# A change to a kernel

A Trainium2 kernel in raw Bass. Each change is traced through the code before it is run; then its result is given, and at the end why.

## The inputs

From the reference program:

~~~python
kernel_name = 'mk_adaln_attn_ffn_d1_seqx_r4_e42df1'
~~~

The reference program's inputs, by name, type and shape:

~~~text
x: float32 [32, 64, 1024]
itok_B_0_15: int32 [32]
itok_B_1_14: int32 [32]
L0_cond_weights: float32 [16, 64, 64]
L0_attn_Wq: float32 [1024, 1024]
L0_attn_Wk: float32 [1024, 1024]
L0_attn_Wv: float32 [1024, 1024]
L0_attn_Wo: float32 [1024, 1024]
L0_cond2_weight: float32 [16, 1024, 1024]
L0_ffn_gate_w: float32 [1025, 3]
L0_ffn_gate_b: float32 [3]
L0_ffn_w1: float32 [3, 1024, 1024]
L0_ffn_b1: float32 [3, 1024]
L0_ffn_w2: float32 [3, 1024, 1024]
L0_ffn_b2: float32 [3, 1024]
~~~

## The kernel

This version passes the check below. Parts that the changes do not touch are left out, as marked.

~~~python
from contextlib import ExitStack
import numpy as np
import concourse.bass as bass
from concourse import mybir
F32 = mybir.dt.float32
F32R = mybir.dt.float32r
I32 = mybir.dt.int32
ALU = mybir.AluOpType
ACT = mybir.ActivationFunctionType
AX = mybir.AxisListType
P = 128
B, T, D = 32, 64, 1024
HEADS, DH = 16, 64
NE = 3
BT = 512
BB = BT // T
NBLK = B * T // BT
NC = D // P
NP = BT // P
# ... lines 20 to 37 stand in the diff
USE_IT = tuple(u + NF // 2 + NC // 2 for u in USE_SLABS)
R_SHIFT, R_PICK, R_COEF, R_STEPS = 9, 21, 33, 44
SPAN0 = 4
C_ID, C_TWO, C_SEL, C_MASK, C_ROT, C_ONE, C_EIGHT, C_FROM, C_TO = 0, 128, 192, 320, 448, 512, 516, 520, 528
C_END = C_TO + BB
def shape_constants():
# ... lines 44 to 52 left out
    plus, minus = np.cos(angle) + np.sin(angle), np.cos(angle) - np.sin(angle)
    c[:, C_ROT:C_ROT + T] = np.concatenate([plus, minus, plus, minus])
    c[:, C_ONE] = 1.0
    c[:, C_EIGHT:C_EIGHT + 4] = tok[:, None] % 4 == np.arange(4)[None, :]
    c[:, C_FROM:C_FROM + BB] = BB - np.arange(BB)
# ... lines 58 to 64 stand in the diff
        snap = (lambda v: v) if fixed else eng.snap
        self.i, self.last = i, last
        self.pos = snap(i * POS_ALL + POS_IT)
        self.fills = [snap(i * FILLS + FILLS0[s]) for s in (0, 3)]
        self.use = [snap(i * USE_IT[j] + USE0[j]) for j in range(2)]
        self.batch = snap(i * BB)
        self.slab = snap(i * NC + NC)
        self.act = snap(i * (NE * NC))
        self.f0 = POS_FLAST if last else POS_F
        self.fuse = (0, 0) if last else USE_SLABS
    def filled(self, off):
        return self.fills[off % RING == 3] + (off // RING + 1)
def build(nc, x_pairs, x_cols, ids_mix, ids_adapter, mix_w, wq, wk, wv, wo, adapter_w, gate_w,
          gate_last, gate_b, w1, b1, w2, b2, consts, out):
    ctx = ExitStack()
    with ctx:
        def sb(name, shape, dt=F32):
            return ctx.enter_context(nc.sbuf_tensor(name, shape, dt))
        def sem(name):
            return ctx.enter_context(nc.semaphore(name))
# ... lines 85 to 90 stand in the diff
        ot_hi = sb("ot_hi", [P, NC, BT], F32R)
        ot_lo = sb("ot_lo", [P, NC, BT], F32R)
        yy = sb("yy", [P, NC, BB, 2, T], F32R)
        xT = sb("xT", [P, NC, BT])
        scratch = sb("scratch", [P, 4 * D])
        x_nat = scratch[:, :].rearrange("p (n d) -> p n d", n=NP)
# ... lines 97 to 104 left out
        mix = qk_land[:, 1].rearrange("p c h u i -> p (c h u i)")[:, 0:NP * P].rearrange("p (n k) -> p n k", n=NP)
# ... lines 106 to 126 left out
        idm = sb("idm", [1, B], I32)
        ida = sb("ida", [1, B], I32)
# ... lines 129 to 146 left out
        banks = ctx.enter_context(nc.psum_tensor("banks", [P, 8, 512], F32))
        GB = [0, 1]
# ... lines 149 to 155 stand in the diff
            return banks[:, pair[0]:pair[1] + 1, :].rearrange("p a (n h t) -> p (a n) h t", n=2, h=2)
# ... lines 157 to 166 stand in the diff
        w_lo = sem("w_lo")
        x_hi, x_lo = sem("x_hi"), sem("x_lo")
        mixw_hi, mixw_lo = sem("mixw_hi"), sem("mixw_lo")
        gwr_hi, gwr_lo = sem("gwr_hi"), sem("gwr_lo")
        mixed = sem("mixed")
        h_hi, h_lo = sem("h_hi"), sem("h_lo")
        gemm_done = sem("gemm_done")
        drained = [sem("drained0"), sem("drained1")]
# ... lines 175 to 180 left out
        pv_done, o_hi, o_lo = sem("pv_done"), sem("o_hi"), sem("o_lo")
        x1_hi, x1_lo = sem("x1_hi"), sem("x1_lo")
        y_copied, abs_summed = sem("y_copied"), sem("abs_summed")
        yt_done, y_hi, y_lo = sem("yt_done"), sem("y_hi"), sem("y_lo")
        lt_done, lt_copied = sem("lt_done"), sem("lt_copied")
        router_mm, router_exp, picked_mm = sem("router_mm"), sem("router_exp"), sem("picked_mm")
        r_step = sem("r_step")
        coef_ready, coef_spread = sem("coef_ready"), sem("coef_spread")
        spans_ready = sem("spans_ready")
        act_scaled, act_hi, act_lo = sem("act_scaled"), sem("act_hi"), sem("act_lo")
        bias_added = sem("bias_added")
        out_stored = [sem("out_stored0"), sem("out_stored1")]
# ... lines 193 to 198 stand in the diff
            first = eng.value_load(spans[0:1, 0, bass.ds(e, 1)], min_val=0, max_val=BB - SPAN0)
            size = eng.value_load(spans[0:1, 1, bass.ds(e, 1)], min_val=SPAN0, max_val=BB)
# ... lines 201 to 205 left out
        def _(sp):
            def fill(pos, s, src):
                sp.wait_ge(w_hi, pos + 1)
                sp.wait_ge(w_lo, pos + 1)
                sp.dma_start(raw[:, s, :], src).then_inc(raw_ready[s], 16)
# ... lines 211 to 230 stand in the diff
            sp.dma_start(gw_last[:, :], gate_last.to_broadcast((P, NE))).then_inc(const_landed, 16)
            sp.dma_start(gb[:, :], gate_b.to_broadcast((P, NE))).then_inc(const_landed, 16)
            sp.dma_start(b1_t[:, :, :], b1).then_inc(const_landed, 16)
            sp.dma_start(b2_t[:, :, :], b2).then_inc(const_landed, 16)
            with sp.Fori(0, NC) as m:
                for j in range(2):
                    sp.wait_ge(w_hi, m * SLAB0 + (j + 1))
                    if j == 1:
# ... lines 239 to 252 stand in the diff
                k = Counts(sp, i, last)
                if not last:
# ... lines 255 to 271 stand in the diff
                            for s in range(RING):
                                fill(k.pos + (g * RING + (k.f0 + (e * 2 + j) * NC + s)), s,
                                     w[g * RING + (e * NC + s), :, :])
                if not last:
                    with sp.If(i < NBLK - 2):
                        sp.wait_ge(act_lo, k.act + NE * NC)
# ... lines 278 to 291 stand in the diff
                even, odd = qk_land[:, j, :, :, 0, :], qk_land[:, j, :, :, 1, :]
                pool.wait_ge(qk_landed[j], slab * 16 + 16)
                pool.wait_ge(w_hi, pos + 1)
# ... lines 295 to 318 left out
            def iteration(i, last):
                k = Counts(pool, i, last)
# ... lines 321 to 327 stand in the diff
                    softmax(k.slab + (NC - 1))
                    zero_mix()
                for n in range(NC):
                    use = k.fuse[n % 2] + NF // 2 - NC // 2 + n // 2
                    done = k.use[n % 2] + (use + 2)
                    if not last:
                        done = pool.snap(done)
# ... lines 335 to 347 left out
        def _(pe):
# ... lines 349 to 352 left out
            def wait_piece(pos):
                pe.wait_ge(w_hi, pos + (1 + RING))
                pe.wait_ge(w_lo, pos + (1 + RING))
# ... lines 356 to 361 left out
            def chunks(s, bank, src, cs, ready=None, span=(0, BB)):
# ... lines 363 to 365 left out
                for c in cs:
                    if ready is not None:
                        ready_hi, ready_lo, base = ready
                        pe.wait_ge(ready_hi, base + (c + 1))
                        pe.wait_ge(ready_lo, base + (c + 1))
                    w = slice(c * P, c * P + P)
                    hi, lo = moving(src, c, span)
                    mm = three(dst, w_hi_t[:, s, w], w_lo_t[:, s, w], hi, lo, c == 0, c == NC - 1)
                return mm
            def gemm(pos, s, bank, use, src, ready=None, n=1, span=(0, BB)):
# ... lines 376 to 387 stand in the diff
                    for p in range(NP):
                        w = slice(p * P, p * P + P)
                        mm = three(banks[:, MB[c % 4], w], ha_hi[:, c, w], ha_lo[:, c, w],
                                   mix_hi[:, p, :], mix_lo[:, p, :], True, True)
                    mm.then_inc(mixed, 1)
            def turn_probs(slab):
                pe.wait_ge(sm_probs, slab + 1)
                pe.wait_ge(v_hi, slab + 1)
                pe.wait_ge(v_lo, slab + 1)
                for h in range(2):
                    for p in range(NP):
                        mm = pe.transpose(banks[:, TB[h], p * P:p * P + P], probs[:, h, p, :], ident)
                    mm.then_inc(pt_done, 1)
            def outputs(slab, pair):
# ... lines 402 to 409 left out
            def turn_values(copied):
                pe.wait_ge(drained[0], copied)
                for p in range(NP):
                    w = slice(p * P, p * P + P)
                    mm = pe.transpose(banks[:, TB[0], w], vT[:, w], ident)
                mm.then_inc(vt_done, 1)
            def scores(slab):
                pe.wait_ge(qk_hi, slab * 2 + 2)
                pe.wait_ge(qk_lo, slab * 2 + 2)
                for p in range(NP):
                    for h in range(2):
                        w, r = slice(p * P, p * P + P), slice(h * DH, h * DH + DH)
# ... lines 422 to 443 stand in the diff
                    wait_turned(k, b - 1)
                for c in range(NC):
                    mm = pe.matmul(banks[:, TB[1], c * T:c * T + T], y_nat[:, c * P:c * P + P],
                                   cst[:, C_TWO:C_TWO + T], start=True, stop=True)
                mm.then_inc(yt_done, 1)
            def wait_turned(k, b):
# ... lines 450 to 457 stand in the diff
                gemm(pos, 0, 0, m * 2, "ha", (h_hi, h_lo, 0) if first else None)
                gemm(pos + 1, 1, 1, m, "ha")
                if not first:
                    turn_probs(m - 1)
                gemm(pos + 2, 2, 0, m * 2 + 1, "ha", n=2)
                if not first:
# ... lines 464 to 469 stand in the diff
            pe.wait_ge(gwr_lo, 1)
# ... lines 471 to 473 left out
            for n in range(2):
                wait_piece(POS_O0 + n)
                pe.wait_ge(drained[n], USE_SLABS[n] + 1)
                chunks(n, GB[n], "ot", range(NC - 1), (o_hi, o_lo, 0) if n == 0 else None)
            turn_probs(NC - 1)
# ... lines 479 to 513 stand in the diff
            def expert_piece(k, f, g, ready=None, span=(0, BB)):
                src = "ha" if f // NC % 2 else "yy"
                gemm(k.pos + (g * RING + (k.f0 + f)), f % RING, f % 2,
                     k.use[f % 2] + (g * 2 + (k.fuse[f % 2] + f // 2)), src, ready, 1, span)
# ... lines 518 to 523 stand in the diff
                for c in range(NC):
                    for u in range(2):
                        mm = pe.matmul(dst, gw_two[:, c, :], yy[:, c, :, u, :],
                                       start=(c == 0 and u == 0), stop=(c == NC - 1 and u == 1))
                mm.then_inc(lt_done, 1)
                expert_piece(k, 0, 0)
                pe.wait_ge(abs_summed, k.batch + BB)
# ... lines 531 to 575 left out
                    for_span(pe, k, e, pieces)
# ... lines 577 to 595 stand in the diff
        @block.scalar
        def _(act):
            def copy(dst, src):
                return act.activation(dst, src, ACT.Copy)
            def split(pos, s, filled, n=1):
                act.wait_ge(raw_ready[s], filled * 16)
                if not (isinstance(pos, int) and pos < RING):
# ... lines 603 to 616 stand in the diff
                act.wait_ge(drained[j], rotated)
                copy(qk_hi_t[:, j, :], rot[:, j, :]).then_inc(qk_hi, 1)
            def exp(slab):
                act.wait_ge(sm_shift, slab + 1)
                act.activation(probs, probs, ACT.Exp).then_inc(sm_exp, 1)
            def probs_hi(slab):
                for h in range(2):
                    act.wait_ge(pt_done, slab * 2 + (h + 1))
                    copy(pt_hi_t[:, h, :], banks[:, TB[h], :]).then_inc(pt_hi, 1)
            def copy_values(done):
                act.wait_ge(gemm_done, done)
                copy(vT, banks[:, GB[0], :]).then_inc(drained[0], 1)
            def values_hi(slab):
                act.wait_ge(vt_done, slab + 1)
                copy(v_hi_t[:, :, :].rearrange("p n k -> p (n k)"), banks[:, TB[0], :]).then_inc(v_hi, 1)
            def out_hi(slab, m, pair):
                act.wait_ge(pv_done, slab + 1)
                for h in range(2):
                    r = slice(h * DH, h * DH + DH)
                    ins = copy(ot_hi[r, m, :].rearrange("p (n t) -> p n t", n=NP), o_banks(pair)[r, :, h, :])
                ins.then_inc(o_hi, 1)
# ... lines 638 to 646 stand in the diff
                yt = banks[:, TB[1], :].rearrange("p (c t) -> p c t", c=NC)
                copy(yy[:, :, b, 0, :], yt).then_inc(y_hi, 1)
                for u, t in enumerate((slice(VISION, T), slice(0, VISION))):
                    ins = act.activation(junk[:, :, t], yt[:, :, t], ACT.Abs, accum_out=abs_sum_t[:, u, b:b + 1])
                ins.then_inc(abs_summed, 1)
            act.sem_inc(w_hi, RING)
            def plain_slab(m, first):
# ... lines 654 to 662 left out
                if not first:
                    out_hi(m - 1, m - 1, YB)
# ... lines 665 to 673 stand in the diff
            plain_slab(0, True)
            with act.Fori(1, NC) as m:
                plain_slab(m, False)
            exp(NC - 1)
            split(POS_O0 + 2, 2, FILLS0[2] - 1)
# ... lines 679 to 693 stand in the diff
                    split(k.pos + (g * RING + off), off % RING, k.filled(off) + g)
                def activate(e, f, g, func):
                    act.wait_ge(gemm_done, k.pos + (g * RING + (k.f0 + f + 1)))
                    act.activation(act_t[:, f % 2, :], banks[:, GB[f % 2], :], func,
                                   bias=b1_t[:, e, bass.ds(g * RING + f % NC, 1)])\
                        .then_inc(drained[f % 2], 1)
                def scaled_hi(e, m, g):
# ... lines 701 to 707 stand in the diff
                act.wait_ge(lt_done, k.i + 1)
                copy(l_two[:, :], banks[0:8, YB[0], :]).then_inc(lt_copied, 1)
# ... lines 710 to 742 left out
            def iteration(i, last):
                k = Counts(act, i, last)
# ... lines 745 to 768 stand in the diff
                            rotated_hi(slab, 0, k.use[0] + (2 * m + 2))
                        elif piece == "k":
                            ahead(off)
                            rotated_hi(slab, 1, k.use[1] + (m + 2))
# ... lines 773 to 801 stand in the diff
        @block.vector
        def _(dve):
            def minus(dst, src, hi):
                return dve.tensor_tensor(dst, src, hi.bitcast(F32), ALU.subtract)
            def lo_piece(pos, s, n=1):
                dve.wait_ge(w_hi, pos + (1 + RING))
                minus(w_lo_t[:, s, :], raw[:, s, :], w_hi_t[:, s, :]).then_inc(w_lo, n)
# ... lines 809 to 812 left out
            def split_x(blk):
                for p in range(NP):
                    w = slice(p * P, p * P + P)
                    dve.wait_ge(x_hi, blk * NP + (p + 1))
                    minus(ha_lo[:, :, w], x_nat[:, p, :].rearrange("p (c d) -> p c d", c=NC),
# ... lines 818 to 825 stand in the diff
                dve.wait_ge(gemm_done, done)
                dve.tensor_tensor(rot[:, j, :].rearrange("p (b t) -> p b t", b=BB),
                                  banks[:, GB[j], :].rearrange("p (b t) -> p b t", b=BB), rot_f, ALU.mult)\
                    .then_inc(drained[j], 1)
            def rotated_lo(slab, j, rotated):
                dve.wait_ge(qk_hi, slab * 2 + (j + 1))
                dve.wait_ge(drained[j], rotated)
                minus(qk_lo_t[:, j, :], rot[:, j, :], qk_hi_t[:, j, :]).then_inc(qk_lo, 1)
# ... lines 834 to 842 left out
            def softmax_sum(slab):
                dve.wait_ge(sm_exp, slab + 1)
                dve.tensor_reduce(row_sum[:, :], pr, AX.X, ALU.add).then_inc(sm_sum, 1)
                dve.wait_ge(sm_sum, slab + 1)
                dve.reciprocal(row_inv[:, :], row_sum[:, :]).then_inc(sm_inv, 1)
            def probs_lo(slab):
                for h in range(2):
                    dve.wait_ge(pt_hi, slab * 2 + (h + 1))
                    minus(pt_lo_t[:, h, :], banks[:, TB[h], :], pt_hi_t[:, h, :]).then_inc(pt_lo, 1)
            def values_lo(slab):
                dve.wait_ge(v_hi, slab + 1)
                minus(v_lo_t[:, :, :].rearrange("p n k -> p (n k)"), banks[:, TB[0], :],
                      v_hi_t[:, :, :].rearrange("p n k -> p (n k)")).then_inc(v_lo, 1)
            def out_lo(slab, m, pair):
                dve.wait_ge(o_hi, slab + 1)
                for h in range(2):
                    r = slice(h * DH, h * DH + DH)
                    ins = minus(ot_lo[r, m, :].rearrange("p (n t) -> p n t", n=NP), o_banks(pair)[r, :, h, :],
                                ot_hi[r, m, :].rearrange("p (n t) -> p n t", n=NP))
                ins.then_inc(o_lo, 1)
            def turned_y(k, b):
                dve.wait_ge(y_hi, k.batch + (b + 1))
                dve.wait_ge(abs_summed, k.batch + (b + 1))
                minus(yy[:, :, b, 1, :], banks[:, TB[1], :].rearrange("p (c t) -> p c t", c=NC),
                      yy[:, :, b, 0, :]).then_inc(y_lo, 1)
# ... lines 868 to 953 left out
            def plain_slab(m, first):
# ... lines 955 to 966 left out
                lo_piece(m * SLAB0 + (SLAB0 + 1), 1)
# ... lines 968 to 976 stand in the diff
            plain_slab(0, True)
            with dve.Fori(1, NC) as m:
                plain_slab(m, False)
            softmax_sum(NC - 1)
# ... lines 981 to 1001 stand in the diff
                    lo_piece(k.pos + (g * RING + off), off % RING)
                def scale(e, f, g=0):
                    if e * NC + f % NC > 1:
                        dve.wait_ge(act_lo, k.act + (g * RING + (e * NC + f % NC - 1)))
                    dve.wait_ge(drained[f % 2], k.use[f % 2] + (g * 2 + (k.fuse[f % 2] + f // 2 + 2)))
# ... lines 1007 to 1071 left out
            def iteration(i, last):
                k = Counts(dve, i, last)
# ... lines 1074 to 1091 stand in the diff
                                softmax_sum(slab - 1)
                            rotate(0, k.pos + (off + 1))
                            rotated_lo(slab, 0, k.use[0] + (2 * m + 2))
                        elif piece == "k":
                            rotate(1, k.pos + (off + 1))
# ... lines 1097 to 1119 stand in the diff
def kernel(**inputs):
    import concourse.bacc as _bacc
# ... lines 1122 to 1156 left out
~~~

## The check

Each version is built for the chip and then run in the instruction-level simulator with its race detector on. The run must end, and the outputs must be finite and agree with the reference within bounds. A version can fail by a data race, a semaphore race, a deadlock, NaN or inf, wrong values, a read of memory that it has not written, or a refusal by the build. The simulator fills memory that was never written with NaN and refuses most reads of bytes that still belong to an earlier tile. The race detector takes semaphore waits and drains, with what follows from them, as order. Queue order serves between TensorE's matmuls and transposes, except in the row-tile case below; on another engine it does not order a compute instruction's write after an earlier compute instruction's read, whatever the distance. It also counts as data races, when nothing orders them, two engines on one PSUM bank and 32-partition quadrant, reads included; two matmuls from different row tiles of one tiling mode into one bank and quadrant; and two Pool instructions in which different Q7 cores both read or both write the same 16 partitions, the cores being counted from each operand's start partition. A wait on an engine's compute instruction covers its earlier compute instructions. Most reads of SBUF or PSUM bytes last written under another tensor's name are refused, padding included.

## Change 1, to the kernel above

~~~diff
--- before.py
+++ after.py
@@ -20,18 +20,25 @@
 RING = 4
 GC = 8
 VISION = int(T * 0.3)
+WARM = 13
 WOVEN = ["q", 0, 1, "k", 2, 3, "v", 4, 5, 6, 7]
 NW = len(WOVEN)
-LAST = ["q", 0, 1, "k", 2, 3, 4, 5, 6, 7, "v"]
+NWOVEN = 6
+PLAIN = ["q", "k", "v"]
+FIRST = BB - NWOVEN
+WO = [("o", 0), ("o", 1)]
+for _c in range(NC):
+    WO += [(b, _c) for b in range(FIRST)] + ([("o", _c + 2)] if _c + 2 < NC else [])
+NWO = len(WO)
 SLAB0 = RING
 POS_O0 = NC * SLAB0
-POS_IT = POS_O0 + NC
+POS_IT = POS_O0 + NWO
 NF = NE * 2 * NC
-POS_F = NC * NW
-POS_FLAST = BB * NC
+POS_F = NWOVEN * NW + (NC - NWOVEN) * len(PLAIN)
+POS_FLAST = NWOVEN * NC
 POS_O = POS_F + NF
-POS_ALL = POS_O + NC
-FILLS0 = (NC + NC // RING,) * 3 + (NC // RING,)
+POS_ALL = POS_O + NWO
+FILLS0 = (NC + NWO // RING,) * 3 + (NWO // RING,)
 FILLS = POS_ALL // RING
 USE_SLABS = (2 * NC, NC)
 USE0 = tuple(u + NC // 2 for u in USE_SLABS)
@@ -58,7 +65,9 @@
     c[:, C_TO:C_TO + BB] = 1 + np.arange(BB)
     return c
 def order(m):
-    return WOVEN if m < NC - 1 else LAST
+    return WOVEN if m < NWOVEN else PLAIN
+def slab_pos(m):
+    return min(m, NWOVEN) * NW + max(m - NWOVEN, 0) * len(PLAIN)
 class Counts:
     def __init__(self, eng, i, last):
         fixed = isinstance(i, int)
@@ -85,6 +94,7 @@
         raw = sb("raw", [P, RING, D])
         w_hi_t = sb("w_hi_t", [P, RING, D], F32R)
         w_lo_t = sb("w_lo_t", [P, RING, D], F32R)
+        warm = raw[:, RING - 1, 0:BT]
         qk_land = sb("qk_land", [P, 2, NC, 2, 2, 32])
         ha_hi = sb("ha_hi", [P, NC, BT], F32R)
         ha_lo = sb("ha_lo", [P, NC, BT], F32R)
@@ -149,7 +159,7 @@
         YB = [2, 3]
         TB = [4, 5]
         SB = [6, 7]
-        MB = TB + SB
+        MB = GB + [TB[0], YB[1]]
         CB = [SB[0], SB[1], YB[0]]
         ident = cst[:, C_ID:C_ID + P]
         def o_banks(pair):
@@ -157,10 +167,11 @@
         const_landed = sem("const_landed")
         ids_landed = sem("ids_landed")
         mix_zeroed = sem("mix_zeroed")
+        warm_zeroed = sem("warm_zeroed")
         gw_zeroed = sem("gw_zeroed")
         raw_ready = [sem(f"raw_ready{s}") for s in range(RING)]
         qk_landed = [sem("q_landed"), sem("k_landed")]
-        x_landed = sem("x_landed")
+        x_landed = [sem("x_landed0"), sem("x_landed1")]
         mix_landed = sem("mix_landed")
         xT_landed = [sem("xT_landed0"), sem("xT_landed1")]
         w_hi = sem("w_hi")
@@ -193,6 +204,15 @@
         block = ctx.enter_context(nc.Block())
         N_CONST = 7
         HC = NC // 2
+        def load_mix(eng, blk, zeroed):
+            eng.wait_ge(mix_zeroed, zeroed)
+            for b in range(BB):
+                a = eng.value_load(idm[0:1, bass.ds(blk * BB + b, 1)], min_val=0, max_val=15)
+                h = b % 2
+                eng.dma_start(mix[h * T:h * T + T, b // 2, h * T:h * T + T], mix_w[a, :, :])\
+                   .then_inc(mix_landed, 16)
+        def out_banks(m):
+            return YB if m >= NWOVEN else SB
         def adapter_banks(k, b):
             return ((YB, SB)[b % 2], 2) if k.last else (YB, 1)
         def for_span(eng, k, e, body):
@@ -211,20 +231,17 @@
             def land(m, js=(0, 1)):
                 for j, w in [(j, (wq, wk)[j]) for j in js]:
                     sp.dma_start(qk_land[:, j], w[m, :, :]).then_inc(qk_landed[j], 16)
-            def load_mix(blk, zeroed):
-                sp.wait_ge(mix_zeroed, zeroed)
-                for b in range(BB):
-                    a = sp.value_load(idm[0:1, bass.ds(blk * BB + b, 1)], min_val=0, max_val=15)
-                    h = b % 2
-                    sp.dma_start(mix[h * T:h * T + T, b // 2, h * T:h * T + T], mix_w[a, :, :])\
-                      .then_inc(mix_landed, 16)
+            def load_tokens(blk):
+                for h in range(2):
+                    p = slice(h * NP // 2, (h + 1) * NP // 2)
+                    sp.dma_start(x_nat[:, p, :], x_pairs[blk, :, p, :]).then_inc(x_landed[h], 16)
             def load_x(blk, zeroed):
-                sp.dma_start(x_nat, x_pairs[blk, :, :, :]).then_inc(x_landed, 16)
-                load_mix(blk, zeroed)
+                load_tokens(blk)
+                load_mix(sp, blk, zeroed)
             sp.dma_start(idm[:, :], ids_mix).then_inc(ids_landed, 16)
-            sp.dma_start(x_nat, x_pairs[0, :, :, :]).then_inc(x_landed, 16)
+            load_tokens(0)
             sp.wait_ge(ids_landed, 16)
-            load_mix(0, 1)
+            load_mix(sp, 0, 1)
             sp.dma_start(ida[:, :], ids_adapter).then_inc(const_landed, 16)
             sp.dma_start(cst[:, :], consts).then_inc(const_landed, 16)
             sp.dma_start(gw[:, :, :], gate_w).then_inc(const_landed, 16)
@@ -239,14 +256,18 @@
                         sp.wait_ge(mixw_lo, 1)
                     land(m, (j,))
                 fill(m * SLAB0 + 2, 2, wv[m, :, :])
-            for n in range(6):
-                fill(POS_O0 + n, n % RING, wo[n, :, :])
+            def fill_wo(pos0, js, blk):
+                ids = [sp.value_load(ida[0:1, bass.ds(blk * BB + b, 1)], min_val=0, max_val=15)
+                       for b in range(FIRST)]
+                for j in js:
+                    b, c = WO[j]
+                    fill(pos0 + j, j % RING, wo[c, :, :] if b == "o" else adapter_w[ids[b] * NC + c, :, :])
+            sp.wait_ge(const_landed, 16 * N_CONST)
+            fill_wo(POS_O0, range(6), 0)
             sp.wait_ge(pt_done, 2 * NC)
             sp.wait_ge(vt_done, NC)
             load_x(1, 2)
-            for n in range(6, NC):
-                fill(POS_O0 + n, n % RING, wo[n, :, :])
-            sp.wait_ge(const_landed, 16 * N_CONST)
+            fill_wo(POS_O0, range(6, NWO), 0)
             def iteration(i, last):
                 if not last:
                     mixw = sp.snap(i + 2)
@@ -255,17 +276,26 @@
                     land(0, (0,))
                     sp.wait_ge(mixw_lo, mixw)
                     land(0, (1,))
-                for b in range(BB):
-                    a = sp.value_load(ida[0:1, bass.ds(i * BB + b, 1)], min_val=0, max_val=15)
-                    for w, piece in enumerate(range(NC) if last else order(b)):
-                        off = b * (NC if last else NW) + w
-                        if piece == "v":
-                            fill(k.pos + off, off % RING, wv[b, :, :])
-                            if b < NC - 1:
-                                sp.wait_ge(w_hi, k.pos + (b * NW + WOVEN.index("k") + 1 + RING))
-                                land(b + 1)
-                        elif isinstance(piece, int):
-                            fill(k.pos + off, off % RING, adapter_w[a * NC + piece, :, :])
+                def adapters(b):
+                    return sp.value_load(ida[0:1, bass.ds(i * BB + b, 1)], min_val=0, max_val=15) * NC
+                if last:
+                    for b in range(FIRST, BB):
+                        a = adapters(b)
+                        for c in range(NC):
+                            off = (b - FIRST) * NC + c
+                            fill(k.pos + off, off % RING, adapter_w[a + c, :, :])
+                else:
+                    for m in range(NC):
+                        a = adapters(m + FIRST) if m < NWOVEN else None
+                        for w, piece in enumerate(order(m)):
+                            off = slab_pos(m) + w
+                            if piece == "v":
+                                fill(k.pos + off, off % RING, wv[m, :, :])
+                                if m < NC - 1:
+                                    sp.wait_ge(w_hi, k.pos + (slab_pos(m) + order(m).index("k") + 1 + RING))
+                                    land(m + 1)
+                            elif isinstance(piece, int):
+                                fill(k.pos + off, off % RING, adapter_w[a + piece, :, :])
                 for e in range(NE):
                     for j, w in enumerate((w1, w2)):
                         with sp.Fori(0, NC // RING) as g:
@@ -278,14 +308,14 @@
                         blk = nc.s_assert_within(i + 2, 2, NBLK - 1, skip_runtime_bounds_check_because=
                                                  "the branch is taken only where i + 2 is a block")
                         load_x(blk, i + 3)
-                    for n in range(NC):
-                        fill(k.pos + (POS_O + n), n % RING, wo[n, :, :])
+                    fill_wo(k.pos + POS_O, range(NWO), i + 1)
             with sp.Fori(0, NBLK - 1) as i:
                 iteration(i, False)
             iteration(NBLK - 1, True)
         @block.gpsimd
         def _(pool):
             pool.memset(mix, 0.0).then_inc(mix_zeroed, 1)
+            pool.memset(warm, 0.0).then_inc(warm_zeroed, 1)
             pool.memset(gw_two[:, :, :].bitcast(F32), 0.0).then_inc(gw_zeroed, 1)
             def take(j, slab, pos, s):
                 r = raw[:, s, :].rearrange("p (c h u i) -> p c h u i", c=NC, h=2, u=2)
@@ -321,7 +351,7 @@
                 if not last:
                     for m in range(NC):
                         for j, what in enumerate("qk"):
-                            off = m * NW + order(m).index(what)
+                            off = slab_pos(m) + order(m).index(what)
                             take(j, k.slab + m, k.pos + off, off % RING)
                         if m > 0:
                             softmax(k.slab + (m - 1))
@@ -376,12 +406,12 @@
                 wait_piece(pos)
                 pe.wait_ge(drained[bank], use + 1)
                 chunks(s, GB[bank], src, range(NC), ready, span).then_inc(gemm_done, n)
-            def mix_tokens(blk):
+            def mix_tokens(blk, cs=range(NC)):
                 pe.wait_ge(mixw_hi, blk + 1)
                 pe.wait_ge(mixw_lo, blk + 1)
                 pe.wait_ge(x_hi, blk * NP + NP)
                 pe.wait_ge(x_lo, blk * NP + NP)
-                for c in range(NC):
+                for c in cs:
                     if c >= len(MB):
                         pe.wait_ge(h_hi, blk * NC + (c - 3))
                         pe.wait_ge(h_lo, blk * NC + (c - 3))
@@ -422,22 +452,23 @@
                         mm = three(banks[:, SB[h], w], qk_hi_t[r, 0, w], qk_lo_t[r, 0, w],
                                    qk_hi_t[r, 1, w], qk_lo_t[r, 1, w], True, True)
                 mm.then_inc(score_done, 1)
-            def adapter_piece(k, b, c, off):
-                wait_piece(k.pos + off)
+            def adapter_piece(pos, s, batch, b, c, pair):
+                wait_piece(pos)
                 if b == 0:
-                    pe.wait_ge(x1_hi, k.batch + (c + 1))
-                    pe.wait_ge(x1_lo, k.batch + (c + 1))
-                pair, lag = adapter_banks(k, b)
-                if c == 0 and b >= lag:
-                    pe.wait_ge(y_copied, k.batch + (b - lag + 1))
+                    pe.wait_ge(x1_hi, batch + (c + 1))
+                    pe.wait_ge(x1_lo, batch + (c + 1))
                 still = yy[:, c, b, :, :].rearrange("p u t -> p (u t)")
                 for half in range(2):
                     w = slice(half * 512, half * 512 + 512)
-                    pe.matmul(banks[:, pair[half], :], still, w_hi_t[:, off % RING, w],
-                              start=(c == 0), stop=False)
-                    mm = pe.matmul(banks[:, pair[half], :], still, w_lo_t[:, off % RING, w],
+                    pe.matmul(banks[:, pair[half], :], still, w_hi_t[:, s, w], start=(c == 0), stop=False)
+                    mm = pe.matmul(banks[:, pair[half], :], still, w_lo_t[:, s, w],
                                    start=False, stop=(c == NC - 1))
                 mm.then_inc(gemm_done, 1)
+            def next_adapter(k, b, c, off):
+                pair, lag = adapter_banks(k, b)
+                if c == 0:
+                    pe.wait_ge(y_copied, k.batch + (b - lag + 1))
+                adapter_piece(k.pos + off, off % RING, k.batch, b, c, pair)
             def turn_y(k, b):
                 pe.wait_ge(y_copied, k.batch + (b + 1))
                 if b > 0:
@@ -450,8 +481,13 @@
                 pe.wait_ge(y_hi, k.batch + (b + 1))
                 pe.wait_ge(y_lo, k.batch + (b + 1))
                 pe.wait_ge(abs_summed, k.batch + (b + 1))
-            def project(pos0, use, n, ready=None):
-                gemm(pos0 + n, n % RING, n % 2, use[n % 2] + n // 2, "ot", ready)
+            def project(pos0, use, batch, js):
+                for j in js:
+                    b, c = WO[j]
+                    if b == "o":
+                        gemm(pos0 + j, j % RING, c % 2, use[c % 2] + c // 2, "ot")
+                    else:
+                        adapter_piece(pos0 + j, j % RING, batch, b, c, (YB, SB)[b])
             ones = cst[:, C_ONE:C_ONE + 1].to_broadcast((P, P))
             def plain_slab(m, first):
                 pos = m * SLAB0
@@ -464,6 +500,9 @@
                     outputs(m - 1, YB)
                 turn_values(m * 2 + 3)
                 scores(m)
+            pe.wait_ge(warm_zeroed, 1)
+            for _ in range(WARM):
+                pe.matmul(banks[:, GB[0], :], warm[:, 0:P], warm, start=True, stop=True)
             mix_tokens(0)
             pe.wait_ge(const_landed, 16 * N_CONST)
             pe.wait_ge(gwr_hi, 1)
@@ -479,35 +518,36 @@
             outputs(NC - 1, YB)
             for n in range(2):
                 chunks(n, GB[n], "ot", [NC - 1], (o_hi, o_lo, 0)).then_inc(gemm_done, 1)
-            for n in range(2, NC):
-                project(POS_O0, USE_SLABS, n)
+            project(POS_O0, USE_SLABS, 0, range(2, NWO))
             def woven_slab(k, m):
                 slab = k.slab + m
                 for w, piece in enumerate(order(m)):
-                    off = m * NW + w
+                    off = slab_pos(m) + w
                     if piece == "q":
                         gemm(k.pos + off, off % RING, 0, k.use[0] + 2 * m, "ha",
                              (h_hi, h_lo, k.batch + NC) if m == 0 else None)
                     elif piece == "k":
                         gemm(k.pos + off, off % RING, 1, k.use[1] + m, "ha")
                         if m > 0:
-                            if m > 1:
-                                wait_turned(k, m - 2)
+                            wait_turned(k, min(m, BB - 1))
                             turn_probs(slab - 1)
                     elif piece == "v":
                         gemm(k.pos + off, off % RING, 0, k.use[0] + (2 * m + 1), "ha")
+                        if m == NWOVEN:
+                            pe.wait_ge(y_copied, k.batch + BB)
                         if m > 0:
-                            outputs(slab - 1, SB)
-                        if m == NC - 1:
-                            turn_y(k, m)
+                            outputs(slab - 1, out_banks(m))
+                        if m == NWOVEN:
+                            turn_y(k, BB - 1)
+                        if m >= NWOVEN:
                             turn_values(k.use[0] + (2 * m + 3))
                     else:
-                        adapter_piece(k, m, piece, off)
-                        if piece == 4 and m < NC - 1:
+                        next_adapter(k, m + FIRST, piece, off)
+                        if piece == 4:
                             turn_values(k.use[0] + (2 * m + 3))
                         if piece == 5 and m > 0:
-                            turn_y(k, m - 1)
-                if m > 0:
+                            turn_y(k, m + FIRST - 1)
+                if 0 < m < NWOVEN:
                     pe.wait_ge(o_hi, slab)
                     pe.wait_ge(o_lo, slab)
                 scores(slab)
@@ -518,6 +558,9 @@
             def experts(k):
                 if k.last:
                     turn_y(k, BB - 1)
+                else:
+                    pe.wait_ge(o_hi, k.slab + (NC - 1))
+                    pe.wait_ge(o_lo, k.slab + (NC - 1))
                 pe.wait_ge(y_hi, k.batch + BB)
                 pe.wait_ge(y_lo, k.batch + BB)
                 dst = banks[0:GC, YB[0], :].rearrange("p (b t) -> p b t", b=BB)
@@ -577,19 +620,24 @@
             def iteration(i, last):
                 k = Counts(pe, i, last)
                 if last:
-                    for b in range(BB):
+                    turn_y(k, 0)
+                    for b in range(FIRST, BB):
                         for c in range(NC):
-                            adapter_piece(k, b, c, b * NC + c)
-                            if c == 3 and b > 0:
+                            next_adapter(k, b, c, (b - FIRST) * NC + c)
+                            if c == 3:
                                 turn_y(k, b - 1)
                     experts(k)
                     return
-                mix_tokens(i + 1)
+                mix_tokens(i + 1, range(4))
+                turn_y(k, 0)
+                mix_tokens(i + 1, (4, 5))
+                turn_y(k, 1)
+                mix_tokens(i + 1, (6, 7))
                 for m in range(NC):
                     woven_slab(k, m)
                 experts(k)
-                for n in range(NC):
-                    project(k.pos + POS_O, [k.use[j] + (USE_SLABS[j] + NF // 2) for j in range(2)], n)
+                project(k.pos + POS_O, [k.use[j] + (USE_SLABS[j] + NF // 2) for j in range(2)], k.slab,
+                        range(NWO))
             with pe.Fori(0, NBLK - 1) as i:
                 iteration(i, False)
             iteration(NBLK - 1, True)
@@ -603,14 +651,14 @@
                     act.wait_ge(gemm_done, pos - (RING - 1))
                 copy(w_hi_t[:, s, :], raw[:, s, :]).then_inc(w_hi, n)
             def split_x(blk):
-                act.wait_ge(x_landed, blk * 16 + 16)
                 for p in range(NP):
+                    act.wait_ge(x_landed[p // (NP // 2)], blk * 16 + 16)
                     copy(ha_hi[:, :, p * P:p * P + P], x_nat[:, p, :].rearrange("p (c d) -> p c d", c=NC))\
                         .then_inc(x_hi, 1)
                 act.wait_ge(mix_landed, blk * (16 * BB) + 16 * BB)
                 copy(mix_hi[:, :, :], mix).then_inc(mixw_hi, 1)
-            def mixed_hi(blk):
-                for c in range(NC):
+            def mixed_hi(blk, cs=range(NC)):
+                for c in cs:
                     act.wait_ge(mixed, blk * NC + (c + 1))
                     copy(ha_hi[:, c, :], banks[:, MB[c % 4], :]).then_inc(h_hi, 1)
             def rotated_hi(slab, j, rotated):
@@ -638,9 +686,8 @@
             def x1_piece(batch, n, added):
                 act.wait_ge(drained[n % 2], added)
                 copy(yy[:, n, :, 0, :], xT[:, n, :].rearrange("p (b t) -> p b t", b=BB)).then_inc(x1_hi, 1)
-            def copy_y(k, b, done):
+            def copy_y(b, done, pair):
                 act.wait_ge(gemm_done, done)
-                pair, _ = adapter_banks(k, b)
                 copy(y_nat, banks[:, pair[0]:pair[0] + 2, :].rearrange("p a n -> p (a n)")).then_inc(y_copied, 1)
             def turned_y(k, b):
                 act.wait_ge(yt_done, k.batch + (b + 1))
@@ -665,9 +712,11 @@
                 split(m * SLAB0 + (SLAB0 + 1), 1, m + 2)
                 values_hi(m)
             split_x(0)
+            mixed_hi(0, range(NC - 2))
             split(0, 0, 1)
+            mixed_hi(0, [NC - 2])
             split(1, 1, 1)
-            mixed_hi(0)
+            mixed_hi(0, [NC - 1])
             act.wait_ge(const_landed, 16 * N_CONST)
             act.wait_ge(gw_zeroed, 1)
             copy(gw_two[:, :, 0:NE], gw[:, :, :]).then_inc(gwr_hi, 1)
@@ -679,15 +728,16 @@
             probs_hi(NC - 1)
             out_hi(NC - 1, NC - 1, YB)
             k0 = Counts(act, 0, False)
-            def project_piece(pos, filled, n, batch, use):
-                split(pos, (n + 3) % RING, filled)
-                x1_piece(batch, n, use[n % 2] + (n // 2 + 2))
-            for n in range(NC):
-                off = n + 3 - NC
-                filled = k0.filled(off) if off >= 0 else FILLS0[(n + 3) % RING] - (1 if off < -RING else 0)
-                project_piece(POS_IT + off, filled, n, 0, USE_SLABS)
-                if n == 3:
-                    split_x(1)
+            def project(k, off0, batch, use, split_next):
+                for j, (b, n) in enumerate(WO):
+                    if j == NWO - 1:
+                        copy_y(0, k.pos + (off0 + j), YB)
+                    split(k.pos + (off0 + j + 3), (j + 3) % RING, k.filled(off0 + j + 3))
+                    if b == "o":
+                        x1_piece(batch, n, use[n % 2] + (n // 2 + 2))
+                        if n == 3:
+                            split_next()
+            project(k0, -NWO, 0, USE_SLABS, lambda: split_x(1))
             def experts(k):
                 def split_ahead(f, g=0):
                     off = k.f0 + f + 3
@@ -701,7 +751,7 @@
                     act.wait_ge(act_scaled, k.act + (g * RING + (e * NC + m + 1)))
                     copy(ha_hi[:, g * RING + m, :], scaled_t[:, m % 2, :]).then_inc(act_hi, 1)
                 if k.last:
-                    copy_y(k, BB - 1, k.pos + k.f0)
+                    copy_y(BB - 1, k.pos + k.f0, SB)
                     turned_y(k, BB - 1)
                 else:
                     exp(k.slab + (NC - 1))
@@ -745,24 +795,31 @@
                 def ahead(off):
                     split(k.pos + (off + 3), (off + 3) % RING, k.filled(off + 3))
                 if last:
-                    for b in range(BB):
+                    turned_y(k, 0)
+                    copy_y(1, k.pos, SB)
+                    for b in range(FIRST, BB):
                         for c in range(NC):
-                            ahead(b * NC + c) if c or not b else None
-                            if c == 0 and b > 0:
-                                copy_y(k, b - 1, k.pos + b * NC)
-                                ahead(b * NC + c)
-                            if c == 4 and b > 0:
+                            off = (b - FIRST) * NC + c
+                            if c == 0 and b > FIRST:
+                                copy_y(b - 1, k.pos + off, adapter_banks(k, b - 1)[0])
+                            ahead(off)
+                            if c == 4:
                                 turned_y(k, b - 1)
                     experts(k)
                     return
-                mixed_hi(i + 1)
+                mixed_hi(i + 1, range(4))
+                turned_y(k, 0)
+                copy_y(1, k.pos, SB)
+                mixed_hi(i + 1, (4, 5))
+                turned_y(k, 1)
+                mixed_hi(i + 1, (6, 7))
                 for m in range(NC):
                     slab = k.slab + m
                     for w, piece in enumerate(order(m)):
-                        off = m * NW + w
+                        off = slab_pos(m) + w
                         if piece == "q":
-                            if m > 0:
-                                copy_y(k, m - 1, k.pos + off)
+                            if 0 < m <= NWOVEN:
+                                copy_y(m + FIRST - 1, k.pos + off, YB)
                             ahead(off)
                             if m > 0:
                                 exp(slab - 1)
@@ -773,29 +830,25 @@
                             if m > 0:
                                 probs_hi(slab - 1)
                         elif piece == "v":
-                            if m == NC - 1:
-                                copy_y(k, m, k.pos + off)
                             ahead(off)
                             copy_values(k.pos + (off + 1))
                             if m > 0:
-                                out_hi(slab - 1, m - 1, SB)
-                            if m == NC - 1:
-                                turned_y(k, m)
+                                out_hi(slab - 1, m - 1, out_banks(m))
+                            if m == NWOVEN:
+                                turned_y(k, BB - 1)
+                            if m >= NWOVEN:
                                 values_hi(slab)
                         else:
                             ahead(off)
-                            if piece == 4 and m < NC - 1:
+                            if piece == 4:
                                 values_hi(slab)
                             if piece == 6 and m > 0:
-                                turned_y(k, m - 1)
+                                turned_y(k, m + FIRST - 1)
                 experts(k)
-                for n in range(NC):
-                    off = POS_O + n + 3
-                    project_piece(k.pos + off, k.filled(off), n, k.slab,
-                                  [k.use[j] + (USE_SLABS[j] + NF // 2) for j in range(2)])
-                    if n == 3:
-                        with act.If(i < NBLK - 2):
-                            split_x(i + 2)
+                def split_next():
+                    with act.If(i < NBLK - 2):
+                        split_x(i + 2)
+                project(k, POS_O, k.slab, [k.use[j] + (USE_SLABS[j] + NF // 2) for j in range(2)], split_next)
             with act.Fori(0, NBLK - 1) as i:
                 iteration(i, False)
             iteration(NBLK - 1, True)
@@ -818,8 +871,8 @@
                           ha_hi[:, :, w]).then_inc(x_lo, 1)
                 dve.wait_ge(mixw_hi, blk + 1)
                 minus(mix_lo[:, :, :], mix, mix_hi[:, :, :]).then_inc(mixw_lo, 1)
-            def mixed_lo(blk):
-                for c in range(NC):
+            def mixed_lo(blk, cs=range(NC)):
+                for c in cs:
                     dve.wait_ge(h_hi, blk * NC + (c + 1))
                     minus(ha_lo[:, c, :], banks[:, MB[c % 4], :], ha_hi[:, c, :]).then_inc(h_lo, 1)
             def rotate(j, done):
@@ -968,9 +1021,11 @@
                 values_lo(m)
                 softmax_max(m)
             split_x(0)
+            mixed_lo(0, range(NC - 2))
             lo_piece(0, 0)
+            mixed_lo(0, [NC - 2])
             lo_piece(1, 1)
-            mixed_lo(0)
+            mixed_lo(0, [NC - 1])
             dve.wait_ge(const_landed, 16 * N_CONST)
             dve.wait_ge(gwr_hi, 1)
             minus(gw_two[:, :, 4:4 + NE], gw[:, :, :], gw_two[:, :, 0:NE]).then_inc(gwr_lo, 1)
@@ -981,21 +1036,24 @@
             lo_piece(POS_O0 + 2, 2)
             probs_lo(NC - 1)
             out_lo(NC - 1, NC - 1, YB)
-            def project_piece(pos, blk, n, ahead, batch, use):
-                if n % HC == 0:
-                    dve.wait_ge(xT_landed[n // HC], blk * 16 + 16)
-                dve.wait_ge(gemm_done, pos + 1)
-                dve.tensor_tensor(xT[:, n, :], banks[:, GB[n % 2], :], xT[:, n, :], ALU.add)\
-                    .then_inc(drained[n % 2], 1)
-                lo_piece(ahead, (n + 3) % RING)
-                dve.wait_ge(x1_hi, batch + (n + 1))
-                dve.wait_ge(drained[n % 2], use[n % 2] + (n // 2 + 2))
-                minus(yy[:, n, :, 1, :], xT[:, n, :].rearrange("p (b t) -> p b t", b=BB),
-                      yy[:, n, :, 0, :]).then_inc(x1_lo, 1)
-            for n in range(NC):
-                project_piece(POS_O0 + n, 0, n, POS_O0 + n + 3, 0, USE_SLABS)
-                if n == 3:
-                    split_x(1)
+            def project(pos0, blk, batch, use, split_next):
+                for j, (b, n) in enumerate(WO):
+                    if b != "o":
+                        lo_piece(pos0 + j + 3, (j + 3) % RING)
+                        continue
+                    if n % HC == 0:
+                        dve.wait_ge(xT_landed[n // HC], blk * 16 + 16)
+                    dve.wait_ge(gemm_done, pos0 + j + 1)
+                    dve.tensor_tensor(xT[:, n, :], banks[:, GB[n % 2], :], xT[:, n, :], ALU.add)\
+                        .then_inc(drained[n % 2], 1)
+                    lo_piece(pos0 + j + 3, (j + 3) % RING)
+                    dve.wait_ge(x1_hi, batch + (n + 1))
+                    dve.wait_ge(drained[n % 2], use[n % 2] + (n // 2 + 2))
+                    minus(yy[:, n, :, 1, :], xT[:, n, :].rearrange("p (b t) -> p b t", b=BB),
+                          yy[:, n, :, 0, :]).then_inc(x1_lo, 1)
+                    if n == 3:
+                        split_next()
+            project(POS_O0, 0, 0, USE_SLABS, lambda: split_x(1))
             def experts(k):
                 def ahead(f, g=0):
                     off = k.f0 + f + 3
@@ -1074,18 +1132,23 @@
                 def ahead(off):
                     lo_piece(k.pos + (off + 3), (off + 3) % RING)
                 if last:
-                    for b in range(BB):
+                    turned_y(k, 0)
+                    for b in range(FIRST, BB):
                         for c in range(NC):
-                            ahead(b * NC + c)
-                            if c == 4 and b > 0:
+                            ahead((b - FIRST) * NC + c)
+                            if c == 4:
                                 turned_y(k, b - 1)
                     experts(k)
                     return
-                mixed_lo(i + 1)
+                mixed_lo(i + 1, range(4))
+                turned_y(k, 0)
+                mixed_lo(i + 1, (4, 5))
+                turned_y(k, 1)
+                mixed_lo(i + 1, (6, 7))
                 for m in range(NC):
                     slab = k.slab + m
                     for w, piece in enumerate(order(m)):
-                        off = m * NW + w
+                        off = slab_pos(m) + w
                         ahead(off)
                         if piece == "q":
                             if m > 0:
@@ -1097,23 +1160,24 @@
                             rotated_lo(slab, 1, k.use[1] + (m + 2))
                             if m > 0:
                                 probs_lo(slab - 1)
-                        elif piece == "v" and m > 0:
-                            out_lo(slab - 1, m - 1, SB)
-                            if m == NC - 1:
-                                turned_y(k, m)
+                        elif piece == "v":
+                            if m > 0:
+                                out_lo(slab - 1, m - 1, out_banks(m))
+                            if m == NWOVEN:
+                                turned_y(k, BB - 1)
+                            if m >= NWOVEN:
                                 values_lo(slab)
-                        elif piece == 4 and m < NC - 1:
+                        elif piece == 4:
                             values_lo(slab)
                         elif piece == 6 and m > 0:
-                            turned_y(k, m - 1)
+                            turned_y(k, m + FIRST - 1)
                     softmax_max(slab)
                 experts(k)
-                for n in range(NC):
-                    project_piece(k.pos + (POS_O + n), i + 1, n, k.pos + (POS_O + n + 3), k.slab,
-                                  [k.use[j] + (USE_SLABS[j] + NF // 2) for j in range(2)])
-                    if n == 3:
-                        with dve.If(i < NBLK - 2):
-                            split_x(i + 2)
+                def split_next():
+                    with dve.If(i < NBLK - 2):
+                        split_x(i + 2)
+                project(k.pos + POS_O, i + 1, k.slab, [k.use[j] + (USE_SLABS[j] + NF // 2) for j in range(2)],
+                        split_next)
             with dve.Fori(0, NBLK - 1) as i:
                 iteration(i, False)
             iteration(NBLK - 1, True)
~~~

### Trace

1. The hunks in diff order.
   - Constants: WARM, NWOVEN=6, FIRST=2, the list WO, and the POS_*, FILLS0 and `order`/`slab_pos` values.
   - `warm`: a view of raw slot 3.
   - MB changes from banks 4,5,6,7 to `GB + [TB[0], YB[1]]`, which is banks 0,1,4,3.
   - Semaphores: `warm_zeroed` is new, and `x_landed` splits in two.
   - `load_mix` moves, and `out_banks` is new.
   - SP: token loads in halves, `fill_wo`, and adapter fills for b from 2.
   - Pool: a memset of `warm`, and `slab_pos` offsets for q and k.
   - PE: `mix_tokens` takes `cs`; `adapter_piece`, `next_adapter` and `project` mix wo with adapters; warm matmuls; `woven_slab`, `experts` and `iteration` are reordered.
   - ACT and DVE: `split_x`, `mixed_*`, `copy_y`, `project` and `iteration` follow the same order.

2. Position arithmetic. WO is o0, o1, then per c the pieces (0,c), (1,c), and o(c+2) for c<6. That gives 2+16+6 = 24 = NWO. POS_O0=32, POS_IT=56, POS_F = 6*11+2*3 = 72, POS_FLAST=48, POS_O=120, POS_ALL=144. All are multiples of 4, so slot = offset % 4 holds. Fills before the loop: slots 0 to 2 get 8+6=14 and slot 3 gets 6, as FILLS0 says. FILLS = 36. In the last block 48+48 positions are also whole rings. The ring counts close.

3. Does `gemm_done` still count one per position inside `project`? `gemm` increments by n=1, and `adapter_piece` ends in `mm.then_inc(gemm_done, 1)`. DVE waits `pos0 + j + 1` for an o piece at j, which is that piece's own count. Use indices `use[c % 2] + c // 2` advance four per bank, and USE_IT has NC//2=4. This closes.

4. The warm matmuls. Pool writes `warm` and PE waits `warm_zeroed` 1, so the bytes are initialised. Bank 0 is then overwritten by mix c=0 on the same PE queue with a start flag. The first DMA into slot 3 is `fill(35, 3, ...)`, which waits w_hi 36. ACT reaches that only after splits that wait on `gemm_done`, which covers the earlier PE reads. This closes.

5. Can the interleaved list stall? Adapter (0,0) at j=2 waits x1_hi batch+1, supplied by ACT after o0 and DVE's add. ACT at step j has already split position j+2, and its x1 waits need only o pieces already issued. (0,6) at j=20 waits for x1 of n=6, and (0,7) at j=22 for n=7. Both o6 (j=16) and o7 (j=19) come earlier. No cycle appears.

6. Banks 0 and 1 at `mix_tokens(i + 1, range(4))`. Their last readers are DVE's adds for o6 and o7. PE's (0,6) and (0,7) wait x1_hi batch+7 and +8. ACT issues those increments after `act.wait_ge(drained[n % 2], added)`. PE therefore has both adds behind it when mix c=0 and c=1 write banks 0 and 1. These close.

7. Bank 4 (TB[0]) was last read in the preamble by the probs_hi/probs_lo readers of slab 7. The waits of `outputs` are left out, so nothing is built on that bank.

8. Bank 3 (YB[1]) is MB[3], the target of mix c=3. During `project`, adapter batch 0 accumulates in `(YB, SB)[0]`, banks 2 and 3, and finishes with (0,7) at j=22. Its reader is ACT at `if j == NWO - 1: copy_y(0, k.pos + (off0 + j), YB)`. In the preamble this is gemm_done >= 56-24+23 = 55, followed by one copy of both banks and `.then_inc(y_copied, 1)`. Does PE wait for that copy before mix c=3?

9. PE's stream after (0,7), for i=0:
   - Adapter (1,7) at position 55 has `wait_piece(55)`, so w_hi >= 60. ACT issued that split at step j=20, three steps before copy_y. Because b=1, there is no x1 wait.
   - `mix_tokens(1, range(4))` waits mixw_hi 2, mixw_lo 2, x_hi 8 and x_lo 8. All come from `split_x(1)`, which ACT and DVE issue when n == 3 (j=7), long before copy_y.
   - For c = 0..3 the guard `if c >= len(MB)` is false with len(MB)=4, so no h_hi wait stands. The three-term matmuls into `banks[:, MB[c % 4], w]` are issued, and at c=3 they write bank 3.

   The first PE wait on y_copied is in `turn_y(k, 0)`, after `range(4)` is finished. `mixed_hi(1, range(4))` is issued by ACT after copy_y, but its h_hi is first awaited by PE at c=4.

10. Could another engine carry the order? DVE's w_lo for position 55 depends on w_hi 60, again from ACT's j=20 step. DVE's x_lo and mixw_lo depend on step n == 3. SP and Pool are not awaited by PE here. No chain from ACT's copy_y reaches PE before c=3. The ACT read of bank 3, all quadrants, and the PE write of bank 3 are thus unordered. The PSUM page of the Trainium skill says that a TensorE write and a ScalarE read of one bank and quadrant at once is a collision, and that guarding must be by bank and quadrant. Roughly adapter (1,7) and three mix chunks of PE time separate them, but that is timing, not order. The same gap recurs at each later `mix_tokens(i + 1, range(4))`, since `split_x(i + 2)` also sits at n == 3.

11. Other places, briefly.
    - b=1 uses SB (6,7). `copy_y(1, k.pos, SB)` follows `turned_y(k, 0)`, which waits yt_done, so the y_nat overwrite is ordered.
    - `next_adapter(b=2)` waits y_copied batch+2 with lag 1, and in the last block batch+1 with pair YB. Both are right.
    - Slab 6 waits `y_copied` batch+8 before `outputs` goes into YB, and ACT's copy_y(7) sits at q of m=6. This closes.
    - `x_landed[h]` is a count of 16 per block on each half, with one DMA each, and ACT waits the half it copies.
    - `mixed_hi` and `turned_y` alternate in the same order on PE, ACT and DVE, so no stall appears.
    - The aliases of y_nat and junk lie in lines left out and are not judged.

12. Weighing. Counts and piece order hold, and no deadlock was found. The one fault is the move of the fourth mix bank to YB[1] while ACT may still be copying batch 0's adapter result from it, with the first y_copied wait placed after that write. It holds on every iteration with a mix and is first met at i=0. The forecast is a data race on PSUM bank 3 between ACT's copy_y(0) and PE's mix c=3.

Verdict before the run: it fails with a data race (chance of passing: 6 in 100).

### Result

The version deadlocked.

~~~text
DeadlockException: Deadlock detected!
simulate(): machine quiescent with 10 timeline(s) still parked — deadlock:
  Core 0: ACT waits for SP, SP waits for ACT.
  The program has branches, so an instruction said to be still to come may never run.
  Core 0: ACT is stuck at I-19476 (EventSemaphore, just before kernel.py:647): raw_ready2 (Sem107) is 144 and must be >= 208. SP I-403 (DMACopy, kernel.py:230) would add 16, but comes 2 instructions after I-394, where SP is stuck; 52 more instructions would add to it.
  Core 0: SP is stuck at I-394 (EventSemaphore, just before kernel.py:230): w_hi (Sem116) is 38 and must be >= 39. ACT I-19477 (Activation, kernel.py:647) would add 1, but comes 1 instruction after I-19476, where ACT is stuck; 225 more instructions would add to it.
  Core 0: DVE is stuck at I-21883 (TensorTensor, kernel.py:858): w_hi (Sem116) is 38 and must be >= 39. ACT I-19477 (Activation, kernel.py:647) would add 1, but comes 1 instruction after I-19476, where ACT is stuck; 225 more instructions would add to it.
  Core 0: PE is stuck at I-3738 (EventSemaphore, just before kernel.py:380): pt_hi (Sem144) is 14 and must be >= 16. ACT I-19479 (Activation, kernel.py:647) would
~~~

## Trying a fix

ACT waits for raw_ready2 208, thirteen fills, while it stands at 144, nine. The line is `split(POS_O0 + 2, 2, FILLS0[2] - 1)`, position 34. Slot 2 has eight `wv` fills and that of 34, so the ordinal is NC + 1 = 9. The change raised FILLS0[2] from 10 to 14; `- 1` fitted only two output fills per slot. SP needs w_hi 39 to fill position 38, and ACT's blocked split would supply it. A repair must name the ninth fill. Bank reuse also needs mending: bank 3 as steps 8 to 10 find, by y_copied before the mix; and bank 0, where mix c=4 is followed by slab 0's q, whose first chunk waits h counts base + 1 and c=7's guard only base + 4. Fifth-count waits supply that order. The message's PE line is cut.

~~~diff
--- before.py
+++ after.py
@@ -629,4 +629,5 @@
                     experts(k)
                     return
+                pe.wait_ge(y_copied, k.batch + 1)
                 mix_tokens(i + 1, range(4))
                 turn_y(k, 0)
@@ -634,4 +635,6 @@
                 turn_y(k, 1)
                 mix_tokens(i + 1, (6, 7))
+                pe.wait_ge(h_hi, k.batch + (NC + 5))
+                pe.wait_ge(h_lo, k.batch + (NC + 5))
                 for m in range(NC):
                     woven_slab(k, m)
@@ -725,5 +728,5 @@
                 plain_slab(m, False)
             exp(NC - 1)
-            split(POS_O0 + 2, 2, FILLS0[2] - 1)
+            split(POS_O0 + 2, 2, NC + 1)
             probs_hi(NC - 1)
             out_hi(NC - 1, NC - 1, YB)
~~~

The ninth fill of slot 2 is already there, so ACT splits position 34 and frees SP, DVE and PE. ACT's copy_y(0) needs only adapter (0,7), and the fifth h increments need only mix c=4, so the new waits close no cycle. They order the readers of banks 3 and 0 before PE's writes. What remains is risk in left-out lines: aliases of scratch and y_nat, and the bank readers inside `experts`, which the early deadlock hid. Chance of passing: 69 in 100.

The patched version deadlocked.

~~~text
DeadlockException: Deadlock detected!
simulate(): machine quiescent with 10 timeline(s) still parked — deadlock:
  Core 0: SP waits for ACT, ACT waits for SP.
  The program has branches, so an instruction said to be still to come may never run.
  Core 0: SP is stuck at I-1251 (EventSemaphore, just before kernel.py:230): w_hi (Sem116) is 129 and must be >= 130. ACT I-19657 (Activation, kernel.py:650) adds 1 on each pass of its loop, and ACT is stuck in that loop at I-20279; 200 more instructions would add to it.
  Core 0: ACT is stuck at I-20279 (EventSemaphore, just before kernel.py:650): raw_ready1 (Sem106) is 496 and must be >= 512. SP I-568 (DMACopy, kernel.py:230) adds 16 on each pass of its loop, and SP is stuck in that loop at I-1251; 47 more instructions would add to it.
[cut]
~~~

### A second try, on top of the first

The run shows that the first fault is gone: ACT has passed position 34 and another fault shows. Its w_hi 129 counts RING plus positions 0 to 124; it wants position 125, in block 0 offset 69, slab 7's q, slot 1, fill 32 (512). Pool writes that piece, so SP, waiting at position 129, is only behind ACT. ACT's `ahead(66)` at slab 6's q asks for it before `exp(slab - 1)`. Pool takes it after `softmax` of slab 5, whose middle is likely that exp and DVE's `softmax_sum`, also placed behind `ahead(66)`. The change set this off by making slab 6 three pieces, the same as the lead of three. Pool must take slab 7's q before that softmax; moving exp alone would leave DVE blocked. The message is cut before DVE, PE and Pool.

~~~diff
--- before.py
+++ after.py
@@ -351,7 +351,8 @@
                 if not last:
                     for m in range(NC):
-                        for j, what in enumerate("qk"):
-                            off = slab_pos(m) + order(m).index(what)
-                            take(j, k.slab + m, k.pos + off, off % RING)
+                        early = [(0, m + 1)] if NWOVEN <= m < NC - 1 else []
+                        for j, n in ([(0, m)] if m <= NWOVEN else []) + [(1, m)] + early:
+                            off = slab_pos(n) + order(n).index("qk"[j])
+                            take(j, k.slab + n, k.pos + off, off % RING)
                         if m > 0:
                             softmax(k.slab + (m - 1))
~~~

Pool now takes q6, k6, q7, then softmax 5, then k7 and softmax 6. The early take needs the landing of slab 7, which SP issues once k6 is split at offset 64's step, and slot 1 free of offset 65; neither needs softmax 5. Slab 7's k is asked for only at offset 67, after exp. Counts and slots stay as they were. The experts and later blocks have not yet run, and left-out aliases may still hide a race. Chance of passing: 72 in 100.

The patched version passed the check.

The run confirms that the patched version ends and passes; it was not run on a chip. The patch cures both deadlocks. The waits for banks 3 and 0 were tested only together with it. `y_copied` before `range(4)` also stands before chunks 0 to 2, though only chunk 3 needs it. "Pool must take" is too strong: `exp(slab - 1)` and `softmax_sum(slab - 1)` could likely both precede `ahead(off)`. The softmax's middle is a guess at left-out lines.

## Why change 1 failed

The tries explain the first deadlock rightly, and the second as far as the printed lines go. One rule decides them, and it comes from the code and the messages: a wait must be reachable by increments that do not themselves depend on it. Before the change, `- 1` matched the output fills per slot, and every slab of `WOVEN` or `LAST` had eleven pieces, so a lead of three never reached the next slab's q from this slab's q. The debugging page of the Trainium skill lists unsatisfiable semaphore waits as a cause of hangs, so by that rule a chip would hang too (not run).

The bank waits rest on another rule, that of the PSUM page named in step 10. Before the change the mix used `TB + SB`: bank 3 was not a mix target, and slab 0's q wrote bank 0 while the mix readers were on other banks.

The trace in hindsight. Step 2 went wrong. It computed "slots 0 to 2 get 8+6=14" and closed with "The ring counts close" without visiting the users of `FILLS0`. The unchanged line `split(POS_O0 + 2, 2, FILLS0[2] - 1)` is printed in the kernel listing, and `filled * 16` in the body of `split`. Setting 13 against the nine fills up to position 34 shows the deadlock on every schedule.

Step 5's "ACT at step j has already split position j+2" is therefore false from j=0 on, and so is its "No cycle appears": position 38, whose fill waits for the split of position 34, is in the list. Step 12's "Counts and piece order hold", "no deadlock was found" and "The one fault" are false too. The piece order failed in its own right at slab 6, where no step set the lead of three against a slab of three pieces.

Steps 8 to 10 found a further fault, on bank 3, and their argument holds on the printed lines. No run shows it, since the failing version stopped earlier and the patched version waits for `y_copied`. Step 6 cleared banks 0 and 1 only for mix c=0 and c=1. It did not ask who still reads mix c=4 in bank 0 when slab 0's q gemm writes there. No run shows that fault either.

To carry over. When a change lengthens a ring's sequence and redefines its total fill constant, recompute every unchanged wait that derives a count from that constant by a fixed offset, and set it against the fills issued by that position. When a change shortens a repeating group of pieces, set its length against the lead with which each engine asks for a later piece, and check that the producer of that piece does not wait for work placed behind the request.
